# A change to a kernel

A Trainium2 kernel in Tile for eight cores. Each change is traced through the code before it is run; then its result is given, and at the end why.

## The inputs

From the reference program:

~~~python
kernel_name = 'mk_rec_standalone_d1_rec_r8_242de6'
_drawn_inputs = setup_float32
def setup_float32(seed: int=0):
    np.random.seed(seed)
    _w = jnp.asarray
    def _rec_inputs():
        import jax
        import jax.numpy as jnp
        _rk = jax.random.key(0)
        r_x = -0.000718957 + 1.00057 * jax.random.normal(jax.random.fold_in(_rk, 1), (512, 40, 32), jnp.float32)
        return r_x
    r_x = _rec_inputs()
    def _L0_rec_setup():
        import jax, jax.numpy as jnp
        import numpy as np
        B, F0, D = (256, 40, 32)
        LAYER0, LAYER1 = (128, 128)
        key = jax.random.key(0)
        k1, k2, k3 = jax.random.split(key, 3)
        x = jax.random.normal(k1, (B, F0, D), dtype=jnp.float32)
        W0 = jax.random.normal(k2, (F0, F0, LAYER0), dtype=jnp.float32) * 0.05
        b0 = jnp.zeros((LAYER0,), dtype=jnp.float32)
        W1 = jax.random.normal(k3, (F0, LAYER0 // 2, LAYER1), dtype=jnp.float32) * 0.05
        b1 = jnp.zeros((LAYER1,), dtype=jnp.float32)
        return {'x': x, 'W0': W0, 'b0': b0, 'W1': W1, 'b1': b1}
    _L0_rec_all = _L0_rec_setup()
    _L0_rec_in = {k: v for k, v in _L0_rec_all.items() if k in ('W0', 'b0', 'W1', 'b1')}
    del _L0_rec_all
    return {'r_x': r_x, 'L0_rec_W0': _L0_rec_in['W0'], 'L0_rec_b0': _L0_rec_in['b0'], 'L0_rec_W1': _L0_rec_in['W1'], 'L0_rec_b1': _L0_rec_in['b1']}
def setup_float32(seed=0):
    import zlib
    import numpy as np
    out = dict(_drawn_inputs(seed))
    spreads = {'L0_rec_b0': (0.0, 0.312), 'L0_rec_b1': (0.0, 0.1)}
    factors = {}
    for name, (base, spread) in spreads.items():
        noise = np.random.default_rng([zlib.crc32(name.encode()), seed]).standard_normal(out[name].shape)
        drawn = base * np.exp(spread * noise) if base else spread * noise
        out[name] = jnp.asarray(drawn.astype(out[name].dtype))
    for name, factor in factors.items():
        out[name] = (out[name] * factor).astype(out[name].dtype)
    return out
def setup_inputs():
    return {k: jnp.asarray(v).astype(jnp.bfloat16) for k, v in setup_float32(0).items()}
~~~

## The kernel

This version passes the check below.

~~~python
from contextlib import ExitStack
import numpy as np
import ml_dtypes
from concourse import bass, mybir
BF = mybir.dt.bfloat16
F32 = mybir.dt.float32
ACTF = mybir.ActivationFunctionType
ALU = mybir.AluOpType
AX = mybir.AxisListType
F, D, R = 40, 32, 128
NB = 64
CHUNKS = [8, 8, 16, 16, 8, 8]
STARTS = [sum(CHUNKS[:c]) for c in range(len(CHUNKS))]
BY_PE = 3
NT = 7
KR = 120
GD = (1, 8, 15)
GN = (7, 7, 6)
def input_shard_spec():
    return {"r_x": (("core_a", "core_b", "hbm"), None, None)}
def _pairs():
    rows = {}
    for g in range(3):
        for t in range(GN[g]):
            for p in range(39):
                rows[t, 40 * g + p] = divmod(41 * p + GD[g] + t, 40)
    for i in range(F):
        rows[6, 80 + i] = (i, i)
    assert len({frozenset(r) for r in rows.values()}) == 820
    return rows
def _consts():
    sel = np.zeros((104, 4, 128), np.float32)
    cd = np.zeros((128, NT, 56), np.float32)
    for (t, p), (i, j) in _pairs().items():
        base = 64 * (t % 2)
        sel[base + i, t // 2, p] = 1.0
        sel[base + j, t // 2, p] = 1.0
        if i == j:
            cd[p, t, 16 + i] = 2.0
        else:
            cd[p, t, 16 + i] = -1.0
            cd[p, t, 16 + j] = -1.0
    for p in range(64, 80):
        cd[p, 6, p - 64] = 1.0
    selh = np.zeros((64, 4, 128), np.float32)
    for p in range(128):
        for J in range(4):
            selh[4 * (p % 16) + J, J, p] = 1.0
    ident = np.eye(128, dtype=np.float32)
    bf = ml_dtypes.bfloat16
    return (sel.astype(bf).reshape(104, -1),
            np.concatenate([cd.reshape(128, -1), ident], 1).astype(bf),
            selh.astype(bf).reshape(64, -1))
def _ap(t, offset, dims):
    return bass.AP(tensor=t.tensor, offset=t.offset + offset, ap=[list(d) for d in dims])
def kernel(tc, ins, outs):
    nc = tc.nc
    x, w0, b0, w1, b1 = (ins[k][:] for k in ("r_x", "L0_rec_W0", "L0_rec_b0", "L0_rec_W1", "L0_rec_b1"))
    w0_rows = w0.rearrange("i j s -> (i j) s")
    out = outs[0][:, :].rearrange("(r p) f -> p r f", r=8)
    c_sel, c_rest, c_selh = _consts()
    d_sel = nc.inline_tensor(c_sel, name="c_sel")
    d_rest = nc.inline_tensor(c_rest, name="c_rest")
    d_selh = nc.inline_tensor(c_selh, name="c_selh")
    NC = len(CHUNKS)
    ncol = [nb * D for nb in CHUNKS]
    colsl = [slice(s * D, (s + nb) * D) for s, nb in zip(STARTS, CHUNKS)]
    bsl = [slice(s, s + nb) for s, nb in zip(STARTS, CHUNKS)]
    rw = lambda r: r * R
    LO = 1386
    SCR = 2360 - LO
    with (
        tc.sbuf_pool(name="const", bufs=1) as cp,
        tc.sbuf_pool(name="work", bufs=2) as wp,
        tc.tile_pool(name="scr", bufs=1, space=bass.MemoryType.DRAM) as dp,
        tc.psum_pool(name="ps_a", bufs=2) as pa,
        tc.psum_pool(name="ps_b", bufs=1) as pb,
        tc.psum_pool(name="ps_c", bufs=2) as pc,
        ExitStack() as late,
    ):
        xd = [dp.tile([F, n], BF, name=f"xd{c}") for c, n in enumerate(ncol)]
        hd = [dp.tile([64, n], BF, name=f"hd{c}") for c, n in enumerate(ncol)]
        wd = dp.tile([SCR, R], BF, name="wd")
        sel = cp.tile([104, 4, 128], BF, name="sel")
        rest = cp.tile([128, NT * 56 + 128], BF, name="rest")
        cd = rest[:, 0:NT * 56].rearrange("p (t m) -> p t m", t=NT)
        ident = rest[:, NT * 56:]
        selh = cp.tile([64, 4, 128], BF, name="selh")
        xt = [cp.tile([104, n], BF, name=f"xt{c}") for c, n in enumerate((*ncol[:3], sum(ncol[3:])))]
        wn = cp.tile([KR, NT, 128], BF, name="wn")
        wt = cp.tile([KR, NT, 128], BF, name="wt")
        v = cp.tile([KR, NT, 128], BF, name="v")
        w1s = [cp.tile([128, 4, 128], BF, name=f"w1s{i}") for i in range(5)]
        bias_b = cp.tile([128, 2], BF, name="bias_b")
        bias = cp.tile([128, 2], F32, name="bias")
        xa = [cp.tile([128, 5, n], BF, name=f"xa{c}") for c, n in enumerate(ncol)]
        ysum0 = cp.tile([128, NB], BF, name="ysum0")
        ysum1 = cp.tile([128, NB], BF, name="ysum1")
        junk = cp.tile([128, 512], BF, name="junk")
        def xcols(c):
            return (xt[c], slice(0, ncol[c])) if c < 3 else (xt[3], slice(colsl[c].start - colsl[3].start, colsl[c].stop - colsl[3].start))
        late.enter_context(tc.manual_schedule())
        def load_x(e, t, b_lo, nb, part):
            e.dma_start(out=xt[t][part:part + F, :].rearrange("p (b d) -> p b d", d=D),
                        in_=_ap(x, b_lo * F * D, [[D, F], [F * D, nb], [1, D]]))
        def load_xd(e, c):
            e.dma_start(out=xd[c][:].rearrange("i (b d) -> i b d", d=D),
                        in_=_ap(x, STARTS[c] * F * D, [[D, F], [F * D, CHUNKS[c]], [1, D]]))
        def load_xa(e, c):
            e.dma_start(out=xa[c][:].rearrange("p i n -> p (i n)"),
                        in_=xd[c][:].rearrange("(a i) n -> a (i n)", i=5)[:, None, :].to_broadcast([8, 16, 5 * ncol[c]]))
        def upper(e, g):
            e.dma_start(out=wn[40 * g:40 * g + 39, 0:GN[g], :].rearrange("p t s -> p (t s)"),
                        in_=_ap(w0, rw(GD[g]), [[rw(41), 39], [1, rw(GN[g])]]))
        def lower(e, g):
            n = 40 - GD[g] - GN[g] + 1
            e.dma_start(out=wt[40 * g:40 * g + n, 0:GN[g], :],
                        in_=_ap(w0, rw(40 * GD[g]), [[rw(41), n], [rw(40), GN[g]], [1, R]]))
        def lower_wrapped(e, g):
            n = 40 - GD[g] - GN[g] + 1
            e.dma_start(out=wt[40 * g + n:40 * g + 39, 0:GN[g], :],
                        in_=_ap(wd[:], rw(40 * GD[g] + 41 * n - LO), [[rw(41), 39 - n], [rw(40), GN[g]], [1, R]]))
        def load_w1(e, i):
            e.dma_start(out=w1s[i][:].rearrange("p j s -> p (j s)"),
                        in_=_ap(w1, rw(64 * i), [[rw(320), 8], [rw(4), 16], [1, 4 * R]]))
        sp_, ac, po = nc.sync, nc.scalar, nc.gpsimd
        nc.vector.memset(wn[:], 0.0)
        nc.vector.memset(wt[:], 0.0)
        nc.vector.memset(junk[:], 0.0)
        sp_.dma_start(out=wd[1599 - LO:SCR, :], in_=w0_rows[0:SCR - 1599 + LO, :])
        ac.dma_start(out=wd[0:1599 - LO, :], in_=w0_rows[LO:1599, :])
        load_x(sp_, 0, 0, CHUNKS[0], 0)
        ac.dma_start(out=sel[:].rearrange("p t m -> p (t m)"), in_=d_sel[:, :])
        load_x(sp_, 0, 0, CHUNKS[0], 64)
        ac.dma_start(out=rest[:], in_=d_rest[:, :])
        upper(po, 0)
        upper(po, 1)
        upper(po, 2)
        po.dma_start(out=wn[80:120, 6, :], in_=_ap(w0, 0, [[rw(41), 40], [1, R]]))
        lower(sp_, 0)
        lower(po, 1)
        lower(po, 2)
        lower_wrapped(sp_, 0)
        lower_wrapped(sp_, 1)
        lower_wrapped(sp_, 2)
        load_xd(po, 0)
        load_x(sp_, 1, STARTS[1], CHUNKS[1], 0)
        load_x(sp_, 1, STARTS[1], CHUNKS[1], 64)
        sp_.dma_start(out=selh[:].rearrange("p j m -> p (j m)"), in_=d_selh[:, :])
        with nc.allow_non_contiguous_dma(reason="biases"):
            po.dma_start(out=bias_b[:, 0:1], in_=_ap(b0, 0, [[1, 128], [1, 1]]))
        load_xa(sp_, 0)
        load_w1(po, 0)
        load_x(sp_, 2, STARTS[2], CHUNKS[2], 0)
        load_x(sp_, 2, STARTS[2], CHUNKS[2], 64)
        load_w1(sp_, 1)
        load_xd(po, 1)
        load_w1(sp_, 2)
        load_w1(po, 3)
        load_w1(sp_, 4)
        load_xd(po, 2)
        load_xa(sp_, 1)
        with nc.allow_non_contiguous_dma(reason="biases"):
            po.dma_start(out=bias_b[:, 1:2], in_=_ap(b1, 0, [[1, 128], [1, 1]]))
        load_x(sp_, 3, STARTS[3], NB - STARTS[3], 0)
        load_x(sp_, 3, STARTS[3], NB - STARTS[3], 64)
        for c in range(3, NC):
            load_xd(po, c)
        for c in range(2, NC):
            load_xa(po, c)
        z, r0, h0, h1, hr, sps = {}, {}, {}, {}, {}, {}
        def sums(c, half_):
            if half_ == 0:
                z[c] = wp.tile([128, NT, ncol[c]], BF, name="z")
            xs, cs = xcols(c)
            for t in range(4 * half_, min(4 * half_ + 4, NT)):
                if t % 2 == 0:
                    sps[c, t // 2] = pa.tile([128, 2, 512], F32, name="sp", tag="sp")
                base = 64 * (t % 2)
                nc.tensor.matmul(sps[c, t // 2][:, t % 2, :ncol[c]], lhsT=sel[base:base + F, t // 2, :],
                                 rhs=xs[base:base + F, cs], start=True, stop=True)
        def squares(c, k):
            m = min(2, NT - 2 * k)
            nc.scalar.activation(z[c][:, 2 * k:2 * k + m, :], sps[c, k][:, 0:m, :ncol[c]], ACTF.Square)
        def layer0(c):
            h0[c] = pb.tile([128, 512], F32, name="h0", tag="h0")
            for t in range(NT):
                nc.tensor.matmul(h0[c][:, :ncol[c]], lhsT=v[:, t, :], rhs=z[c][0:KR, t, :], start=t == 0, stop=t == NT - 1)
        def relu0(c):
            r0[c] = wp.tile([128, ncol[c]], BF, name="r0")
            nc.scalar.activation(r0[c][:], h0[c][:, :ncol[c]], ACTF.Relu, bias=bias[:, 0:1], scale=0.5)
        def spread_mm(c):
            hr[c] = wp.tile([128, 4, ncol[c]], BF, name="hr", bufs=3)
            n = ncol[c]
            for k in range(2):
                if c == 0:
                    ps = pc.tile([128, 2, n], F32, name="sph", tag="h1")[:]
                elif n <= 256:
                    if k == 0:
                        both = pa.tile([128, 4, 256], F32, name="sp", tag="sp")
                    ps = both[:, 2 * k:2 * k + 2, :n]
                else:
                    ps = pa.tile([128, 2, 512], F32, name="sp", tag="sp")[:, :, :n]
                sps[c, "h", k] = ps
                for q in range(2):
                    nc.tensor.matmul(ps[:, q, :], lhsT=selh[:, 2 * k + q, :], rhs=r0[c][0:64, :], start=True, stop=True)
        def spread_cp(c, k, e):
            (e.copy if e is nc.scalar else e.tensor_copy)(hr[c][:, 2 * k:2 * k + 2, :], sps[c, "h", k])
        def spread_dma(c):
            hr[c] = wp.tile([128, 4, ncol[c]], BF, name="hr", bufs=3)
            nc.sync.dma_start(out=hd[c][:], in_=r0[c][0:64, :])
            nc.sync.dma_start(out=hr[c][:].rearrange("p j n -> p (j n)"),
                              in_=hd[c][:].rearrange("(b j) n -> b (j n)", j=4)[None, :, :].to_broadcast([8, 16, 4 * ncol[c]]))
        def reduce_d(dst, src):
            with nc.allow_low_precision("sums are accumulated in fp32 and rounded once"):
                nc.vector.tensor_reduce(dst, src.rearrange("p (b d) -> p b d", d=D), axis=AX.X, op=ALU.add)
        def red0(c):
            reduce_d(ysum0[64:128, bsl[c]], r0[c][64:128, :])
        def layer1(c, i):
            if i == 0:
                h1[c] = pc.tile([128, 512], F32, name="h1", tag="h1")
            n = ncol[c]
            z1 = wp.tile([128, 4, n], BF, name="z1", bufs=6)
            nc.vector.tensor_mul(z1[:], hr[c][:], xa[c][:, i, None, :].to_broadcast([128, 4, n]))
            for J in range(4):
                nc.tensor.matmul(h1[c][:, :n], lhsT=w1s[i][:, J, :], rhs=z1[:, J, :], start=(i, J) == (0, 0), stop=(i, J) == (4, 3))
        def relu1(c):
            r0[c, 1] = wp.tile([128, ncol[c]], BF, name="r1")
            nc.scalar.activation(r0[c, 1][:], h1[c][:, :ncol[c]], ACTF.Relu, bias=bias[:, 1:2])
        def red1(c):
            reduce_d(ysum1[:, bsl[c]], r0[c, 1][:])
        def send(lo, hi, k):
            n = hi - lo
            yp = pb.tile([n, 192], F32, name="yp", tag="misc")
            nc.tensor.matmul(yp[:, 0:64], lhsT=ysum0[64:128, lo:hi], rhs=ident[64:128, 64:128], start=True, stop=True)
            nc.tensor.matmul(yp[:, 64:192], lhsT=ysum1[:, lo:hi], rhs=ident[:, :], start=True, stop=True)
            nc.vector.tensor_copy(mine[k][:], yp[:])
            cc.remote_dma_broadcast_einops(every[k][:], mine[k][:], remote_sem=cc.sems[k], repeat="R p f -> S p R f")
        def store(lo, hi, k):
            cc.wait_inc(cc.sems[k], 16, acquire=[every[k][:]])
            nc.sync.dma_start(out=out[lo:hi], in_=every[k][:])
        warm = pb.tile([128, 512], F32, name="warm", tag="h0")
        def keep_warm(k):
            for _ in range(k):
                nc.tensor.matmul(warm[:], lhsT=junk[:, 0:128], rhs=junk[:], start=True, stop=True)
        keep_warm(6)
        dps = pb.tile([128, 128], F32, name="dps", tag="misc")
        nc.scalar.activation(junk[:, 0:1], junk[:, 1:2], ACTF.Square)
        sums(0, 0)
        squares(0, 0)
        squares(0, 1)
        keep_warm(2)
        sums(0, 1)
        keep_warm(2)
        squares(0, 2)
        squares(0, 3)
        nc.vector.tensor_add(v[:], wn[:], wt[:])
        nc.vector.tensor_copy(bias[:, 0:1], bias_b[:, 0:1])
        for t in range(NT):
            nc.tensor.matmul(dps[64:120, :], lhsT=cd[0:KR, t, :], rhs=v[:, t, :], start=t == 0, stop=t == NT - 1)
        nc.vector.tensor_copy(v[64:120, 6, :], dps[64:120, :])
        sums(1, 0)
        squares(1, 0)
        squares(1, 1)
        layer0(0)
        relu0(0)
        sums(1, 1)
        squares(1, 2)
        squares(1, 3)
        spread_mm(0)
        spread_cp(0, 0, nc.vector)
        spread_cp(0, 1, nc.scalar)
        layer0(1)
        relu0(1)
        for c in range(NC):
            if c == 2:
                last = STARTS[NC - 1]
                every = [cp.tile([n, 8, 192], BF, name=f"every{n}") for n in (last, NB - last)]
                mine = [cp.tile([n, 192], BF, name=f"mine{n}") for n in (last, NB - last)]
                cc = late.enter_context(tc.collective(
                    replica_groups=[list(range(8))], shared_outs=[e[:] for e in every], sems=2))
            ahead = c + 2 < NC
            if c == 0:
                layer1(0, 0)
                spread_mm(1)
                spread_cp(1, 0, nc.scalar)
                spread_cp(1, 1, nc.scalar)
            if ahead:
                sums(c + 2, 0)
                squares(c + 2, 0)
                squares(c + 2, 1)
            if c:
                layer1(c, 0)
            layer1(c, 1)
            red0(c)
            if ahead and c:
                sums(c + 2, 1)
                squares(c + 2, 2)
                squares(c + 2, 3)
            layer1(c, 2)
            layer1(c, 3)
            if c:
                red1(c - 1)
            if c == NC - 1:
                send(0, last, 0)
            if ahead and c:
                layer0(c + 2)
                relu0(c + 2)
                if c + 2 >= BY_PE:
                    spread_dma(c + 2)
            if c == 0:
                sums(2, 1)
                squares(2, 2)
                squares(2, 3)
            layer1(c, 4)
            if c == 0:
                nc.vector.tensor_copy(bias[:, 1:2], bias_b[:, 1:2])
            if c < NC - 1:
                relu1(c)
            if c == 0:
                layer0(2)
                relu0(2)
            if ahead and c + 2 < BY_PE:
                spread_mm(c + 2)
                spread_cp(c + 2, 0, nc.vector)
                spread_cp(c + 2, 1, nc.scalar)
            if c == NC - 1:
                store(0, last, 0)
        relu1(NC - 1)
        red1(NC - 1)
        send(last, NB, 1)
        store(last, NB, 1)
~~~

## The check

Each version is built for the chip and then run in the instruction-level simulator with its race detector on. The run must end, and the outputs must be finite and agree with the reference within bounds. A version can fail by a data race, a semaphore race, a deadlock, NaN or inf, wrong values, a read of memory that it has not written, or a refusal by the build. The simulator fills memory that was never written with NaN and refuses most reads of bytes that still belong to an earlier tile. Tile gives a tile its slot at its first write; tiles of one tag take their slots in the order in which the code first writes them, while other ready work may be reordered; a deadlock over slots is found when the kernel is built.

## Change 1, to the kernel above

~~~diff
--- before.py
+++ after.py
@@ -9,9 +9,18 @@
 AX = mybir.AxisListType
 F, D, R = 40, 32, 128
 NB = 64
-CHUNKS = [8, 8, 16, 16, 8, 8]
+CHUNKS = [8, 16, 16, 16, 8]
 STARTS = [sum(CHUNKS[:c]) for c in range(len(CHUNKS))]
-BY_PE = 3
+SPREAD = "PPDDD"
+ORDER = """
+    S:00 S:01 q:00 q:01 S:02 q:02 S:03 q:03 S:10 S:11 q:10 L0:00 L0:01 L0:02 q:11 L0:03 S:12 r0:0 S:13 q:12 h:00
+    R0:0 h:01 hc:00 L0:10 q:13 S:20 hc:01 S:21 q:20 L0:11 p:00 L0:12 p:01 q:21 S:22 p:02 L0:13 q:22 p:03 L1:00 S:23
+    p:04 r0:1 L1:01 q:23 R0:1 L0:20 L0:21 h:10 h:11 hc:10 L0:22 hc:11 L0:23 L1:02 r0:2 p:10 S:30 S:31 q:30 L1:03
+    p:11 L1:10 q:31 p:12 L0:30 L0:31 p:13 S:32 S:33 q:32 L1:11 p:14 q:33 L0:32 R0:2 L0:33 L1:12 r0:3 p:20 L1:13 p:21
+    S:40 S:41 L1:04 q:40 R0:3 q:41 L1:14 p:22 r1:0 L0:40 r1:1 L0:41 R1:0 S:42 p:23 S:43 L1:20 q:42 q:43 p:24 L0:42
+    L0:43 L1:21 r0:4 p:30 L1:22 p:31 L1:30 p:32 L1:31 p:33 L1:23 p:34 L1:32 p:40 L1:24 p:41 R0:4 L1:33 r1:2 p:42
+    R1:1 L1:34 R1:2 L1:40 r1:3 L1:41 R1:3 L1:42 p:43 p:44 L1:43 L1:44 r1:4 R1:4
+""".split()
 NT = 7
 KR = 120
 GD = (1, 8, 15)
@@ -168,42 +177,38 @@
             load_xd(po, c)
         for c in range(2, NC):
             load_xa(po, c)
-        z, r0, h0, h1, hr, sps = {}, {}, {}, {}, {}, {}
-        def sums(c, half_):
-            if half_ == 0:
-                z[c] = wp.tile([128, NT, ncol[c]], BF, name="z")
+        z, z1, r0, h0, h1, hr, sps = {}, {}, {}, {}, {}, {}, {}
+        def sums(c, k):
+            if k == 0:
+                z[c] = wp.tile([128, NT, ncol[c]], BF, name="z", bufs=3)
             xs, cs = xcols(c)
-            for t in range(4 * half_, min(4 * half_ + 4, NT)):
-                if t % 2 == 0:
-                    sps[c, t // 2] = pa.tile([128, 2, 512], F32, name="sp", tag="sp")
+            sps[c, k] = pa.tile([128, 2, 512], F32, name="sp", tag="sp")
+            for t in range(2 * k, min(2 * k + 2, NT)):
                 base = 64 * (t % 2)
-                nc.tensor.matmul(sps[c, t // 2][:, t % 2, :ncol[c]], lhsT=sel[base:base + F, t // 2, :],
+                nc.tensor.matmul(sps[c, k][:, t % 2, :ncol[c]], lhsT=sel[base:base + F, k, :],
                                  rhs=xs[base:base + F, cs], start=True, stop=True)
         def squares(c, k):
             m = min(2, NT - 2 * k)
             nc.scalar.activation(z[c][:, 2 * k:2 * k + m, :], sps[c, k][:, 0:m, :ncol[c]], ACTF.Square)
-        def layer0(c):
-            h0[c] = pb.tile([128, 512], F32, name="h0", tag="h0")
-            for t in range(NT):
+        def layer0(c, k):
+            if k == 0:
+                h0[c] = pb.tile([128, 512], F32, name="h0", tag="h0")
+            for t in range(2 * k, min(2 * k + 2, NT)):
                 nc.tensor.matmul(h0[c][:, :ncol[c]], lhsT=v[:, t, :], rhs=z[c][0:KR, t, :], start=t == 0, stop=t == NT - 1)
         def relu0(c):
-            r0[c] = wp.tile([128, ncol[c]], BF, name="r0")
+            r0[c] = wp.tile([128, ncol[c]], BF, name="r0", bufs=3)
             nc.scalar.activation(r0[c][:], h0[c][:, :ncol[c]], ACTF.Relu, bias=bias[:, 0:1], scale=0.5)
-        def spread_mm(c):
-            hr[c] = wp.tile([128, 4, ncol[c]], BF, name="hr", bufs=3)
+        def spread_mm(c, k):
             n = ncol[c]
-            for k in range(2):
-                if c == 0:
-                    ps = pc.tile([128, 2, n], F32, name="sph", tag="h1")[:]
-                elif n <= 256:
-                    if k == 0:
-                        both = pa.tile([128, 4, 256], F32, name="sp", tag="sp")
-                    ps = both[:, 2 * k:2 * k + 2, :n]
-                else:
-                    ps = pa.tile([128, 2, 512], F32, name="sp", tag="sp")[:, :, :n]
-                sps[c, "h", k] = ps
-                for q in range(2):
-                    nc.tensor.matmul(ps[:, q, :], lhsT=selh[:, 2 * k + q, :], rhs=r0[c][0:64, :], start=True, stop=True)
+            if k == 0:
+                hr[c] = wp.tile([128, 4, n], BF, name="hr", bufs=3)
+            if c == 0:
+                ps = pc.tile([128, 2, n], F32, name="sph", tag="h1")[:]
+            else:
+                ps = pa.tile([128, 2, 512], F32, name="sp", tag="sp")[:, :, :n]
+            sps[c, "h", k] = ps
+            for q in range(2):
+                nc.tensor.matmul(ps[:, q, :], lhsT=selh[:, 2 * k + q, :], rhs=r0[c][0:64, :], start=True, stop=True)
         def spread_cp(c, k, e):
             (e.copy if e is nc.scalar else e.tensor_copy)(hr[c][:, 2 * k:2 * k + 2, :], sps[c, "h", k])
         def spread_dma(c):
@@ -216,14 +221,16 @@
                 nc.vector.tensor_reduce(dst, src.rearrange("p (b d) -> p b d", d=D), axis=AX.X, op=ALU.add)
         def red0(c):
             reduce_d(ysum0[64:128, bsl[c]], r0[c][64:128, :])
+        def product(c, i):
+            n = ncol[c]
+            z1[c, i] = wp.tile([128, 4, n], BF, name="z1", bufs=8)
+            nc.vector.tensor_mul(z1[c, i][:], hr[c][:], xa[c][:, i, None, :].to_broadcast([128, 4, n]))
         def layer1(c, i):
+            n = ncol[c]
             if i == 0:
                 h1[c] = pc.tile([128, 512], F32, name="h1", tag="h1")
-            n = ncol[c]
-            z1 = wp.tile([128, 4, n], BF, name="z1", bufs=6)
-            nc.vector.tensor_mul(z1[:], hr[c][:], xa[c][:, i, None, :].to_broadcast([128, 4, n]))
             for J in range(4):
-                nc.tensor.matmul(h1[c][:, :n], lhsT=w1s[i][:, J, :], rhs=z1[:, J, :], start=(i, J) == (0, 0), stop=(i, J) == (4, 3))
+                nc.tensor.matmul(h1[c][:, :n], lhsT=w1s[i][:, J, :], rhs=z1[c, i][:, J, :], start=(i, J) == (0, 0), stop=(i, J) == (4, 3))
         def relu1(c):
             r0[c, 1] = wp.tile([128, ncol[c]], BF, name="r1")
             nc.scalar.activation(r0[c, 1][:], h1[c][:, :ncol[c]], ACTF.Relu, bias=bias[:, 1:2])
@@ -246,87 +253,43 @@
         keep_warm(6)
         dps = pb.tile([128, 128], F32, name="dps", tag="misc")
         nc.scalar.activation(junk[:, 0:1], junk[:, 1:2], ACTF.Square)
-        sums(0, 0)
-        squares(0, 0)
-        squares(0, 1)
-        keep_warm(2)
-        sums(0, 1)
-        keep_warm(2)
-        squares(0, 2)
-        squares(0, 3)
-        nc.vector.tensor_add(v[:], wn[:], wt[:])
-        nc.vector.tensor_copy(bias[:, 0:1], bias_b[:, 0:1])
-        for t in range(NT):
-            nc.tensor.matmul(dps[64:120, :], lhsT=cd[0:KR, t, :], rhs=v[:, t, :], start=t == 0, stop=t == NT - 1)
-        nc.vector.tensor_copy(v[64:120, 6, :], dps[64:120, :])
-        sums(1, 0)
-        squares(1, 0)
-        squares(1, 1)
-        layer0(0)
-        relu0(0)
-        sums(1, 1)
-        squares(1, 2)
-        squares(1, 3)
-        spread_mm(0)
-        spread_cp(0, 0, nc.vector)
-        spread_cp(0, 1, nc.scalar)
-        layer0(1)
-        relu0(1)
-        for c in range(NC):
-            if c == 2:
-                last = STARTS[NC - 1]
+        def pair_weights():
+            nc.vector.tensor_add(v[:], wn[:], wt[:])
+            nc.vector.tensor_copy(bias[:, 0:1], bias_b[:, 0:1])
+            for t in range(NT):
+                nc.tensor.matmul(dps[64:120, :], lhsT=cd[0:KR, t, :], rhs=v[:, t, :], start=t == 0, stop=t == NT - 1)
+            nc.vector.tensor_copy(v[64:120, 6, :], dps[64:120, :])
+        def second_bias():
+            nc.vector.tensor_copy(bias[:, 1:2], bias_b[:, 1:2])
+        def start_h(c):
+            relu0(c)
+            if SPREAD[c] == "D":
+                spread_dma(c)
+        stages = {
+            "S": sums, "q": squares, "L0": layer0, "r0": start_h, "h": spread_mm,
+            "hc": lambda c, k: spread_cp(c, k, (nc.vector, nc.scalar)[k]),
+            "p": product, "L1": layer1, "r1": relu1, "R0": red0, "R1": red1,
+        }
+        before = {"S:02": lambda: keep_warm(2), "L0:00": pair_weights, "r1:0": second_bias}
+        last = STARTS[NC - 1]
+        sent = False
+        cc = None
+        for n_done, item in enumerate(ORDER):
+            name, at = item.split(":")
+            at = [int(a) for a in at]
+            if item == "p:20":
                 every = [cp.tile([n, 8, 192], BF, name=f"every{n}") for n in (last, NB - last)]
                 mine = [cp.tile([n, 192], BF, name=f"mine{n}") for n in (last, NB - last)]
                 cc = late.enter_context(tc.collective(
                     replica_groups=[list(range(8))], shared_outs=[e[:] for e in every], sems=2))
-            ahead = c + 2 < NC
-            if c == 0:
-                layer1(0, 0)
-                spread_mm(1)
-                spread_cp(1, 0, nc.scalar)
-                spread_cp(1, 1, nc.scalar)
-            if ahead:
-                sums(c + 2, 0)
-                squares(c + 2, 0)
-                squares(c + 2, 1)
-            if c:
-                layer1(c, 0)
-            layer1(c, 1)
-            red0(c)
-            if ahead and c:
-                sums(c + 2, 1)
-                squares(c + 2, 2)
-                squares(c + 2, 3)
-            layer1(c, 2)
-            layer1(c, 3)
-            if c:
-                red1(c - 1)
-            if c == NC - 1:
+            if item in before:
+                before[item]()
+            stages[name](*at)
+            if not sent and name == "L1" and {f"R0:{NC - 2}", f"R1:{NC - 2}"} <= set(ORDER[:n_done]):
                 send(0, last, 0)
-            if ahead and c:
-                layer0(c + 2)
-                relu0(c + 2)
-                if c + 2 >= BY_PE:
-                    spread_dma(c + 2)
-            if c == 0:
-                sums(2, 1)
-                squares(2, 2)
-                squares(2, 3)
-            layer1(c, 4)
-            if c == 0:
-                nc.vector.tensor_copy(bias[:, 1:2], bias_b[:, 1:2])
-            if c < NC - 1:
-                relu1(c)
-            if c == 0:
-                layer0(2)
-                relu0(2)
-            if ahead and c + 2 < BY_PE:
-                spread_mm(c + 2)
-                spread_cp(c + 2, 0, nc.vector)
-                spread_cp(c + 2, 1, nc.scalar)
-            if c == NC - 1:
-                store(0, last, 0)
-        relu1(NC - 1)
-        red1(NC - 1)
+                sent = True
+        if not sent:
+            send(0, last, 0)
+        store(0, last, 0)
         send(last, NB, 1)
         store(last, NB, 1)
~~~

### Trace

1. The diff by hunk.
 - Constants: `CHUNKS` becomes `[8, 16, 16, 16, 8]`; `BY_PE` is replaced by `SPREAD` and `ORDER`.
 - `sums`, `squares`, `layer0`: `sums` works per pair of tiles (tag `sp`); `z` gets 3 slots; `layer0` is cut into four parts (tag `h0`).
 - `relu0`, `spread_mm`: `r0` gets 3 slots; each half of a spread takes its own `sp` tile, or an `h1`-tagged `sph` tile for chunk 0.
 - `product` is split from `layer1`; `z1` gets 8 slots.
 - The driver loop becomes a walk over `ORDER`, with `before` hooks, `send` under a condition, and `store(0, last, 0)` after the loop.

2. Chunk arithmetic. The sum is 64, `STARTS` = 0, 8, 24, 40, 56, `ncol` = 256, 512, 512, 512, 256. `xt` has widths 256, 512, 512 and 768. `load_x(sp_, 3, STARTS[3], NB - STARTS[3], 0)` loads 24 batches × 32 = 768 columns. `load_x(sp_, 1, ...)` and `load_x(sp_, 2, ...)` load 512 each. `load_xd` covers 0, 1, 2 explicitly and 3, 4 by `range(3, NC)`; `load_xa` covers 0, 1 and 2..4. Every chunk's `xt` and `xa` is written before its use. `last` is 56, so `every`, `mine` and the output split are 56 + 8 rows.

3. Space. Const tiles come to about 46 KiB, `xa` being 20,480 bytes of it. Work tiles: `z` 3×7168, `r0` 3×1024, `hr` 3×4096, `z1` 8×4096, `r1` 2×1024 = 71,680 bytes. The total is near 116 KiB against about 208 KiB usable. PSUM: `sp` 2 slots × 2 banks, `h0` 1, `misc` 1, `h1` 2: exactly 8. `sph` is [128, 2, 256] fp32 = one bank.

4. Do the `sp` slots (2) ever wait on a later reader? The first writes run S:00, S:01, S:02 (needs q:00, written before), S:03 (q:01), S:10 (q:02), S:11 (q:03), S:12 (q:10), S:13 (q:11), S:20 (q:12), S:21 (q:13), S:22 (q:20), S:23 (q:21), h:10 (q:22), h:11 (q:23), S:30 (hc:10), S:31 (hc:11), S:32 (q:30), S:33 (q:31), S:40 (q:32), S:41 (q:33), S:42 (q:40), S:43 (q:41). Each named reader stands earlier in `ORDER`; the tightest is S:20, where q:12 is a line earlier and q:13 just precedes it. No cycle.

5. `h0` has one slot. `warm` is last written by the hook on `S:02`, before L0:00. Then L0:10 follows r0:0, L0:20 follows r0:1, L0:30 follows r0:2, L0:40 follows r0:3. Does each part find its `z`? L0:03 follows q:03; L0:11 follows q:11; L0:13 follows q:13; L0:23 follows q:23; L0:31 follows q:31; L0:33 follows q:33; L0:43 follows q:43. Parts ascend within every chunk, so `start=t == 0` is first and `stop=t == NT - 1` last.

6. `h1` slots (2): h:00, h:01, then L1:00 (needs hc:00), L1:10 (hc:01), L1:20 (r1:0), L1:30 (r1:1), L1:40 (r1:2). In the text r1:0 and r1:1 precede L1:20, and r1:2 stands before L1:40. All are satisfied. Two groups are open together for chunks 0 and 1, and for 2 and 3. The Trainium skill's PSUM page says that a first matmul clears the written bits of its whole bank, so a shared bank would lose a partial sum; here each open group has its own slot, hence its own bank. The `h0` bank is likewise separate from the `sp` banks that interleave with it.

7. `z1` slots (8), product number m waiting until the matmuls of m−8 earlier products are done. The products are written in order 00..04, 10..14, 20..24, 30..34, 40..44.
 - p:13 (9th) needs L1:00; p:14 needs L1:01; p:20 needs L1:02; p:21 needs L1:03: all earlier.
 - p:22 needs L1:10, the fifth L1 item, which stands after p:11 and before p:22. This is the closest one.
 - p:23 needs L1:11, p:24 L1:12, p:30 L1:13, p:31 L1:04, p:32 L1:14.
 - p:33 needs L1:20, p:34 L1:21, p:40 L1:22, p:41 L1:30, p:42 L1:31: L1:20 and L1:21 stand before L1:22, and the text has `L1:22 p:31 L1:30 p:32 L1:31 p:33 L1:23 p:34 L1:32 p:40 L1:24 p:41 ... p:42`, so each is met.
 - p:43 and p:44 need L1:23 and L1:32, both earlier.
 Each L1 item also follows its own p item: L1:30 follows p:30, L1:34 follows p:34, L1:42 follows p:42, and L1:43 and L1:44 follow p:43 and p:44.

8. `z` (3): q:30 reuses chunk 0's slot after L0:03; q:40 reuses chunk 1's after L0:13. `r0` (3): r0:3 needs h:00, h:01 and R0:0; r0:4 needs h:10, h:11 and R0:1; all earlier. `hr` (3): chunk 3's DMA needs p:00..p:04, chunk 4's needs p:10..p:14, all earlier. `r1` (2): r1:2 needs R1:0; r1:3 needs R1:1, in the text `r1:2 p:42 R1:1 ... r1:3`; r1:4 needs R1:2. No deadlock arises from slots.

9. Is `hr` complete before its products? p:00 follows hc:00 and hc:01; p:10 follows hc:10 and hc:11. p:20, p:30 and p:40 follow r0:2, r0:3 and r0:4, where `start_h` issues both DMAs through `hd[c]`. These are tracked tiles, so the second DMA is made to wait for the first. The SP queue holds only earlier loads and earlier chunks' spread DMAs in front of them, and none waits on compute that comes later.

10. Hooks. `pair_weights` runs before L0:00, so `v` and `bias[:, 0:1]` precede r0:0. `second_bias` runs before r1:0, which is the first relu1; r1:1 comes later. A removed `keep_warm(2)` has no reader. `BY_PE` has no use left.

11. The collective. `every`, `mine` and `cc` are created at `p:20`, ahead of any `send`. Is the `send` condition met after the right sums? It needs R0:3 and R1:3 in `ORDER[:n_done]`; the first L1 item after R1:3 is L1:42. By then R0:0..R0:3 and R1:0, R1:1, R1:2, R1:3 have all been issued, so columns 0..55 of `ysum0` and `ysum1` are written. `sent` prevents a repeat. The first store precedes the second send, as it did before; distinct `cc.sems[k]` and tiles are used. Every core runs the same order. What `tc.collective` emits is not printed, but its uses keep their order.

12. Operands. Matmuls reach at most 512 fp32 columns: one bank. In `sums`, row bases 0 and 64 write different banks by `t % 2`, which answers the skill's warning about row tiles in one bank. In `spread_mm(0, k)` both matmuls use rows 0..63, so they are one row tile. `hr` and `xa` both start at partition 0. The two halves of `hc` read separate slots on Vector and Scalar, so no bank is shared there.

13. Parsing. `"L0:00".split(":")` gives `L0` and digits [0, 0]; `r0`, `r1`, `R0` and `R1` get one digit, matching their functions. Every S, q and L0 index 0..3 and p and L1 index 0..4 appears for all five chunks. No item is missing.

14. Weighing. No fault was met. The riskiest new access is p:22 into its `z1` slot, closed by L1:10 earlier in `ORDER`. The remaining doubt is the unprinted collective and the manual schedule. The forecast is that the version passes.

Verdict before the run: it passes the check (chance of passing: 88 in 100).

### Result

The version passed the check.

## Why change 1 passed

A near version deadlocked:

~~~text
concourse.bass_interp.DeadlockException: Deadlock detected!
 Core 0 deadlocked waiting for Sem101 (collective_0_88), sem=0 is_ge 16 in instruction I-936
 Core 0 deadlocked waiting for Sem97 (barrier_Pool_Activation_PE_DVE_SP_release), sem=0 is_ge 1 in instruction I-883
~~~

From that version to this one:

~~~diff
--- before.py
+++ after.py
@@ -14,11 +14,11 @@
 SPREAD = "PPDDD"
 ORDER = """
-    S:00 S:01 q:00 q:01 S:02 q:02 S:03 q:03 S:10 S:11 q:10 L0:00 L0:01 L0:02 q:11 L0:03 S:12 q:12 S:13 q:13 S:20
-    r0:0 S:21 q:20 h:00 R0:0 h:01 hc:00 L0:10 q:21 L0:11 hc:01 L0:12 L0:13 p:00 S:22 r0:1 S:23 p:01 L1:00 q:22 p:02
-    L0:20 p:03 q:23 L0:21 p:04 h:10 R0:1 h:11 hc:10 L0:22 hc:11 L0:23 L1:01 r0:2 p:10 S:30 S:31 q:30 L1:02 p:11
-    L1:03 q:31 S:32 p:12 L0:30 q:32 S:33 L0:31 p:13 q:33 L0:32 L0:33 p:14 S:40 r0:3 S:41 L1:04 q:40 R0:2 L1:10 q:41
-    R0:3 r1:0 S:42 p:20 S:43 L1:11 q:42 q:43 p:21 L1:12 p:22 L1:13 p:23 L1:20 p:24 L0:40 L0:41 L0:42 L0:43 L1:14
-    p:30 r0:4 L1:21 r1:1 p:31 L1:22 p:32 L1:23 p:33 L1:24 R1:0 p:34 L1:30 r1:2 p:40 L1:31 p:41 p:42 L1:40 L1:41 p:43
-    L1:42 p:44 L1:43 R1:1 L1:44 R1:2 L1:32 r1:4 R0:4 R1:4 L1:33 L1:34 r1:3 R1:3
+    S:00 S:01 q:00 q:01 S:02 q:02 S:03 q:03 S:10 S:11 q:10 L0:00 L0:01 L0:02 q:11 L0:03 S:12 r0:0 S:13 q:12 h:00
+    R0:0 h:01 hc:00 L0:10 q:13 S:20 hc:01 S:21 q:20 L0:11 p:00 L0:12 p:01 q:21 S:22 p:02 L0:13 q:22 p:03 L1:00 S:23
+    p:04 r0:1 L1:01 q:23 R0:1 L0:20 L0:21 h:10 h:11 hc:10 L0:22 hc:11 L0:23 L1:02 r0:2 p:10 S:30 S:31 q:30 L1:03
+    p:11 L1:10 q:31 p:12 L0:30 L0:31 p:13 S:32 S:33 q:32 L1:11 p:14 q:33 L0:32 R0:2 L0:33 L1:12 r0:3 p:20 L1:13 p:21
+    S:40 S:41 L1:04 q:40 R0:3 q:41 L1:14 p:22 r1:0 L0:40 r1:1 L0:41 R1:0 S:42 p:23 S:43 L1:20 q:42 q:43 p:24 L0:42
+    L0:43 L1:21 r0:4 p:30 L1:22 p:31 L1:30 p:32 L1:31 p:33 L1:23 p:34 L1:32 p:40 L1:24 p:41 R0:4 L1:33 r1:2 p:42
+    R1:1 L1:34 R1:2 L1:40 r1:3 L1:41 R1:3 L1:42 p:43 p:44 L1:43 L1:44 r1:4 R1:4
 """.split()
 NT = 7
@@ -289,4 +289,6 @@
                 send(0, last, 0)
                 sent = True
+        if not sent:
+            send(0, last, 0)
         store(0, last, 0)
         send(last, NB, 1)
~~~

The change could most easily have broken at the first `send`. The loop sends only when an `L1` item is traced with `R0:3` and `R1:3` both in `ORDER[:n_done]`. `store(0, last, 0)` follows unconditionally, so its `cc.wait_inc(cc.sems[k], 16, ...)` announces a count whether or not anything was sent.

In the near version `R1:3` is the last item of `ORDER`. No `L1` item follows it, the condition stays false, and that version has no `if not sent:`. The count of 16 is announced on `cc.sems[0]` and no core broadcasts to it; `send(last, NB, 1)` raises only `cc.sems[1]`. The message agrees: `collective_0_88` stands at sem=0, waiting for 16. The second line, a barrier release at 0, is likely just the rest of the core held behind it.

Here the order ends `R1:3 L1:42 p:43 p:44 ... R1:4`, and `R0:3` stands far earlier. So `L1:42` triggers `send(0, last, 0)`, with columns 0 to 55 of both sums already traced. Each of the eight senders' pushes adds 2 to every receiver, 16 in all, which meets the wait. The added `if not sent:` is a fallback that this order does not reach. The rule is a settled fact of the tools: `wait_inc`, as it is called here, only declares a count, and its dependents wait for it.

On a chip. No chip run of this version is shown, and a pass in the simulator leaves that open.

The trace in hindsight. The forecast was right. Step 11 decided it: it asks whether the condition is met and finds `L1:42` after `R1:3`. It checks that the first send comes after its sums, and names the trigger, but does not spell out that a store without a send would hang; the near version shows that.

Step 4's list recounts correctly, but "the tightest is S:20" is false: `S:20` waits on `q:12`, seven items before it, while `S:02` stands only two items after its `q:00`, and `S:11` two after `q:03`. Step 7's "This is the closest one" is false too: `p:22` stands 27 items after the `L1:10` it needs, while `p:40` and `p:41` stand nine items after the `L1:22` and `L1:30` that they need.

Step 14 ranks the `p:22` slot as riskiest; the riskier place is the conditional send. The result settles its doubt about the unprinted collective in the simulator.

To carry over. When a send becomes conditional on its place in a reordered list while the matching wait stays unconditional, find the item that makes the condition true in that very list, or the fallback that sends anyway.
